# A change to a kernel

A Trainium2 kernel in raw Bass for eight cores. Each change is traced through the code before it is run; then its result is given, and at the end why.

## The inputs

From the reference program:

~~~python
kernel_name = 'mk_hybrid_d1_jaxref_r8_827d92'
~~~

The reference program's inputs, by name, type and shape, before any split over the cores:

~~~text
L0_attn_a_x: float32 [2, 1024, 128]
L0_attn_a_Wq: float32 [128, 128]
L0_attn_a_bq: float32 [128]
L0_attn_a_Wkd: float32 [128, 64]
L0_attn_a_bkd: float32 [64]
L0_attn_a_Wku: float32 [32, 256]
L0_attn_a_bku: float32 [256]
L0_attn_a_Wo: float32 [128, 128]
L0_attn_a_bo: float32 [128]
L0_attn_b_W_q: float32 [128, 128]
L0_attn_b_W_k: float32 [128, 128]
L0_attn_b_W_v: float32 [128, 128]
L0_attn_b_W_o: float32 [128, 128]
L0_attn_b_W_down_kv: float32 [128, 32]
L0_attn_b_W_up_k: float32 [32, 128]
L0_attn_b_W_up_v: float32 [32, 128]
L0_ffn_gate_w: float32 [64, 128]
L0_ffn_gate_bias: float32 [64]
L0_ffn_eg_w: float32 [64, 64, 128]
L0_ffn_eu_w: float32 [64, 64, 128]
L0_ffn_ed_w: float32 [64, 128, 64]
L0_ffn_sg_w: float32 [128, 128]
L0_ffn_su_w: float32 [128, 128]
L0_ffn_sd_w: float32 [128, 128]
~~~

## The kernel

This version passes the check below. Parts that the changes do not touch are left out, as marked.

~~~python
from contextlib import ExitStack
import concourse.bass as bass
from concourse import mybir
F32 = mybir.dt.float32
BF16 = mybir.dt.bfloat16
F16 = mybir.dt.float16
ALU = mybir.AluOpType
ACT = mybir.ActivationFunctionType
AX = mybir.AxisListType
U32 = mybir.dt.uint32
P = 128
B, T, C, H = 2, 1024, 128, 16
D = C // H
CORES = 8
KT = T // P
OWN = B * KT // CORES
PAIRS_OF_TILES = KT // OWN
HG = 4
NG = H // HG
BANK = 512
E, I, TOPK, GROUPS, TOPG = 64, 64, 6, 8, 4
PAIRS = E // 2
LAT = 32
EPS = 1e-5
XS, WS, HS = 16.0, 256.0, 16.0
QS = 16.0
TERMS = 3
LS = 4.0
LROWS = TERMS * LAT
DECAY = 0.01
BELOW = -1e30
ROWS1, PITCH1 = TERMS * D, 32
# ... lines 33 to 39 stand in the diff
    def __init__(self, nc, whole, scope, label, like=None):
        self.nc, self.whole, self.scope, self.label = nc, whole, scope, label
        self.sems, self.like = {}, like.sems if like else {}
    def sem(self, *names):
        for n in names:
            if n not in self.sems:
                self.sems[n] = self.like[n] if n in self.like else \
                    self.whole.enter_context(self.nc.semaphore(f"{n}_{self.label}"))
        made = [self.sems[n] for n in names]
        return made if len(made) > 1 else made[0]
    def sb(self, name, shape, dt):
        return self.scope.enter_context(self.nc.sbuf_tensor(f"{name}_{self.label}", shape, dt))
def clear_semaphores(sp, phases):
    numbers = sorted({s.num for ph in phases for s in ph.sems.values()})
    first = numbers[0]
    for n, after in zip(numbers, numbers[1:] + [None]):
        if after != n + 1:
            sp.sem_clear(range(first, n + 1))
            first = after
def kernel_program(nc, ins, spread, out):
    with ExitStack() as whole:
        def keep(s, shape, dt):
            return whole.enter_context(nc.sbuf_tensor(s, shape, dt))
        ps = whole.enter_context(nc.psum_tensor("ps", [P, 8 * BANK], F32))
        def bank(i, n=1):
            return ps[:, i * BANK:(i + n) * BANK]
        phases = {}
        def phase(label, scope, like=None):
            phases[label] = Phase(nc, whole, scope, label, phases.get(like))
            return phases[label]
        row = lambda a: a.rearrange("(o n) -> o n", o=1)
        first = {"ident": (ins["ident"], [P, P], F32), "factors": (ins["factors"], [P, 16], F32),
                 "wq": (ins["wq"], [P, NG, P], F32), "qk_bias": (ins["qk_bias"], [P, 4 * NG], F32),
                 "wkd": (ins["wkd"], [P, 2, LROWS], F32), "bkd": (ins["bkd"], [LROWS, 2], F32),
                 "wku": (ins["wku"], [LROWS, NG * P + C], F32),
                 "bv": (row(ins["bv"]).broadcast_to([P, C]), [P, C], F32)}
        later = {"ident_h": (ins["ident_h"], [P, P], F16),
                 "causal": (ins["causal"], [P, BANK], F32),
# ... lines 78 to 84 stand in the diff
                  "k_decay": (ins["k_decay"], [LROWS, 2, KPOS2 * P], F32),
                  "q_decay": (ins["q_decay"], [P, OWN * P], F32), "diagonal": (ins["diagonal"], [P, 7 * P], F32)}
        w = {key: keep(f"w_{key}", shape, dt) for group in (first, later) for key, (_, shape, dt) in group.items()}
        x_tok = keep("x_tok", [P, KT, C], F32)
        v_group = keep("v_group", [P, KT, NG, HG, 32], F32)
        wh = keep("wh", [P, PAIRS + 1, 3 * P], F16)
        wl = keep("wl", [P, PAIRS + 1, 3 * P], F16)
        first_loaded, later_loaded, second_loaded = (
            whole.enter_context(nc.semaphore(s)) for s in ("first_loaded", "later_loaded", "second_loaded"))
        attn_first = keep("attn_tok", [P, KT, NG, HG, D], F32)
        with ExitStack() as layer:
            def lb(s, shape, dt):
                return layer.enter_context(nc.sbuf_tensor(s, shape, dt))
            q_stack = lb("q_stack", [P, NG, HG, T], F16)
            k_stack = lb("k_stack", [P, NG, T], F16)
            with ExitStack() as scope:
                x_first = scope.enter_context(nc.sbuf_tensor("x_first", [P, KT, C], F32))
                xnT = scope.enter_context(nc.sbuf_tensor("xnT_1", [P, T], F32))
                q_flat = scope.enter_context(nc.sbuf_tensor("q_flat", [P, NG, T], F16))
                with ExitStack() as norm:
                    norm_phase(nc, phase("norm1", norm), x_first, KT, w, xnT, bank,
                               start=(ins["x"], ins["x_own_order"], x_tok, v_group, first_loaded,
                                      [(w[k], first[k][0]) for k in first], later_loaded,
                                      [(w[k], later[k][0]) for k in later]))
                project_first(nc, phase("project1", scope), w, xnT, v_group, q_flat, q_stack, k_stack, bank)
            with ExitStack() as scope:
                attention_phase(nc, phase("attention1", scope), CausalScores(w, q_stack, k_stack), w, v_group,
                                attn_first, bank, later=(later_loaded, len(later)),
                                aside=(ins["experts"], wh, wl, x_tok))
        w |= {key: keep(f"w_{key}", shape, dt) for key, (_, shape, dt) in second.items()}
        with ExitStack() as layer:
            xh, xl = (layer.enter_context(nc.sbuf_tensor(s, [P, T], F16)) for s in ("xh", "xl"))
            score = layer.enter_context(nc.sbuf_tensor("score", [P, KT, E], F32))
            with ExitStack() as scope:
                xnT = scope.enter_context(nc.sbuf_tensor("xnT_2", [P, T], F32))
# ... lines 120 to 126 stand in the diff
            def lb(s, shape, dt):
                return layer.enter_context(nc.sbuf_tensor(s, shape, dt))
            q_stack = lb("q_stack2", [P, STACKS2, PER2, OWN * P], F16)
            k_stack = lb("k_stack2", [P, STACKS2, KPOS2 * P], F16)
# ... lines 131 to 137 stand in the diff
                project_second(nc, phase("project2", scope, "project1"), w, xnT, v_group, q_flat, q_stack, keys, bank)
            with ExitStack() as scope:
                attention_phase(nc, phase("attention2", scope, "attention1"), DecayedScores(w, q_stack, k_stack), w, v_group,
                                attn_tok, bank, keys=keys)
            xh, xl = (lb(s, [P, OWN * P], F16) for s in ("xh2", "xl2"))
            score = lb("score2", [P, OWN, E], F32)
            with ExitStack() as scope:
                xnT = scope.enter_context(nc.sbuf_tensor("xnT_4", [P, OWN * P], F32))
# ... lines 146 to 152 stand in the diff
    width = per * P
    chunks = tiles // per
    ident = w["ident"]
    stats = ph.sb("stats", [P, tiles, 6], F32)
    mv = ph.sb("mv", [P, tiles, 2], F32)
    ve = ph.sb("ve", [P, 4, tiles], F32)
    xn = ph.sb("xn", [P, tiles, C], F32)
    if attention:
        attnT = ph.sb("attnT", [P, tiles * P], F32)
    (attn_turned, attn_ready, out_ps, added, stat_ready, var_ready, preset, rstd_ready, shift_ready, turned,
     xnT_ready, high_ready, logits_ps) = ph.sem(
        "attn_turned", "attn_ready", "out_ps", "added", "stat_ready", "var_ready", "preset", "rstd_ready",
        "shift_ready", "turned", "xnT_ready", "high_ready", "logits_ps")
    xn_ready = [ph.sem(f"xn_ready{k}") for k in range(chunks)]
    by_dve = range(1 if chunks > 1 else 0, chunks)
    if start:
        x_loaded = [ph.sem(f"x_loaded{k}") for k in range(chunks)]
    def some(k):
# ... lines 171 to 173 left out
    def chunk(k):
        return slice(k * width, (k + 1) * width)
    def columns(t):
        return slice(t % per * P, (t % per + 1) * P)
    with nc.Block() as block:
        if start:
            x_in, x_own_order, x_tok, v_group, first_loaded, first, later_loaded, later = start
            @block.sync
            def _(sp):
                x_tiles = x_in.rearrange("(t p) c -> p t c", p=P)
                for k in range(chunks):
                    sp.dma_start(x[:, part(k), :], x_tiles[:, part(k), :]).then_inc(x_loaded[k], 16)
                for dst, src in first:
                    sp.dma_start(dst.ap(), src).then_inc(first_loaded, 16)
                for dst, src in later:
                    sp.dma_start(dst.ap(), src).then_inc(later_loaded, 16)
                sp.dma_start(x_tok[:, :, :], x_own_order.rearrange("(t p) c -> p t c", p=P)).then_inc(later_loaded, 16)
        @block.vector
        def _(dve):
            def statistics(k):
                if attention:
                    dve.wait_ge(out_ps, k + 1)
                    rows = x[:, part(k), :].rearrange("p t c -> p (t c)")
                    nc.vector.tensor_tensor(rows, rows, bank(2 + k % 2)[:, 0:width], ALU.add).then_inc(added, 1)
                    dve.wait_ge(added, k + 1)
# ... lines 199 to 206 left out
                nc.vector.tensor_scalar(ve[:, 0, part(k)], mv[:, part(k), 1], EPS, None, ALU.add).then_inc(var_ready, 1)
            def normalise(k):
# ... lines 209 to 212 left out
                if k in by_dve:
                    dve.wait_ge(shift_ready, k + 1)
                    for t in some(k):
                        nc.vector.tensor_scalar(xn[:, t, :], x[:, t, :], ve[:, 2, t:t + 1], ve[:, 3, t:t + 1],
                                                ALU.mult, ALU.add).then_inc(xn_ready[k], 1)
# ... lines 218 to 240 left out
        def _(pe):
# ... lines 242 to 264 left out
            for t in range(tiles):
                pe.wait_ge(xn_ready[t // per], t % per + 1)
                nc.tensor.transpose(bank(4 + t // per)[:, columns(t)], xn[:, t, :], ident[:, :]).then_inc(turned, 1)
# ... lines 268 to 272 left out
        def _(act):
            if attention:
                for k in range(chunks):
                    act.wait_ge(attn_turned, k + 1)
                    nc.scalar.activation(attnT[:, chunk(k)], bank(k % 2)[:, 0:width], ACT.Copy).then_inc(attn_ready, 1)
# ... lines 278 to 285 left out
            for k in range(chunks):
                act.wait_ge(turned, per * (k + 1))
                nc.scalar.activation(xnT[:, chunk(k)], bank(4 + k)[:, 0:width], ACT.Copy).then_inc(xnT_ready, 1)
# ... lines 289 to 299 left out
def project_first(nc, ph, w, xnT, v_group, q_flat, q_stack, k_stack, bank):
    chunks = T // BANK
    per = BANK // P
# ... lines 303 to 310 left out
    RING = 4
    taken = ph.sb("high_of_low_rows", [P, RING, BANK], F16)
    (scaled, weight_high, weight_split, gelu_ps, gelu_ready, lat_ready, lat_taken, lat_split, qk_ps, taken_ready,
     stacked, v_ps, placed, cleared) = ph.sem(
# ... lines 315 to 318 left out
    def chunk(k):
        return slice(k * BANK, (k + 1) * BANK)
    with nc.Block() as block:
# ... lines 322 to 325 left out
        def _(sp):
            sp.wait_ge(cleared, 1)
            for g in range(NG):
                sp.wait_ge(stacked, (g + 1) * chunks)
                for h in range(HG):
                    rows = slice(PITCH1 * h, PITCH1 * (h + 1))
                    sp.dma_start(q_stack[rows, g, h, :], q_flat[rows, g, :]).then_inc(placed, 16)
            sp.wait_ge(placed, 16 * NG * HG)
        @block.tensor
        def _(pe):
# ... lines 336 to 339 left out
            pe.wait_ge(scaled, 2)
            for j, (o, g, k) in enumerate(jobs):
                if j >= RING:
                    pe.wait_ge(stacked, j - RING + 1)
# ... lines 344 to 358 left out
        def _(act):
# ... lines 360 to 366 left out
            act.wait_ge(scaled, 2)
            for j, (o, g, k) in enumerate(jobs):
# ... lines 369 to 373 left out
                if j >= RING:
                    act.wait_ge(stacked, j - RING + 1)
# ... lines 376 to 380 left out
        def _(dve):
            nc.vector.tensor_scalar(wq[:, :, :], w["wq"][:, :, :], QS, None, ALU.mult).then_inc(scaled, 1)
            nc.vector.tensor_scalar(bias[:, :], w["qk_bias"][:, :], QS, None, ALU.mult).then_inc(scaled, 1)
            dve.wait_ge(scaled, 2)
            dve.wait_ge(weight_high, 1)
            nc.vector.scalar_tensor_tensor(out=wku[:, :], in0=w["wku"][:, :], scalar=LS, in1=wku_high[:, :],
                                           op0=ALU.mult, op1=ALU.subtract).then_inc(weight_split, 1)
            for j, (o, g, k) in enumerate(jobs):
# ... lines 389 to 399 left out
                nc.vector.scalar_tensor_tensor(
                    out=stacks[o][:, g, chunk(k)], in0=bank(4 + j % RING),
                    scalar=bias[:, 2 * o * NG + g:2 * o * NG + g + 1], in1=taken[:, j % RING, :],
                    op0=ALU.add, op1=ALU.subtract).then_inc(stacked, 1)
# ... lines 404 to 410 left out
def project_second(nc, ph, w, xnT, v_group, q_flat, q_stack, keys, bank):
    chunks = T // BANK
    per = BANK // P
# ... lines 414 to 425 left out
    RING, TAKEN = 6, 3
    taken = ph.sb("k_high_of_low_rows", [P, TAKEN, BANK], F16)
    (kv_ps, kv_ready, lat_ps, raw_ready, plain_taken, plain_split, weight_high, weight_split, q_ps, value_ready,
     q_taken_ready, q_stacked, k_ps, k_taken_ready, k_stacked, v_ps, placed, cleared) = ph.sem(
# ... lines 430 to 432 left out
    side_ready, side_taken, side_split = ([ph.sem(f"{n}{c}") for c in range(len(pieces))]
# ... lines 434 to 437 left out
    def chunk(k):
        return slice(k * BANK, (k + 1) * BANK)
# ... lines 440 to 444 left out
    with nc.Block() as block:
        @block.sync
        def _(sp):
            sp.wait_ge(cleared, 1)
            sp.wait_ge(q_stacked, STACKS2)
            for h in range(PER2):
                rows = slice(PITCH2 * h, PITCH2 * (h + 1))
                sp.dma_start(q_stack[rows, :, h, :], q_flat[rows, :, :]).then_inc(placed, 16)
            sp.wait_ge(placed, 16 * PER2)
        @block.tensor
        def _(pe):
# ... lines 456 to 460 left out
            for k in range(chunks):
                nc.tensor.matmul(bank(k), w["b_wk"][:, :], xnT[:, chunk(k)], start=True, stop=False)
                nc.tensor.matmul(bank(k), w["b_wv"][:, :], xnT[:, chunk(k)], start=False, stop=True).then_inc(kv_ps, 1)
# ... lines 464 to 483 left out
        def _(act):
# ... lines 485 to 496 left out
            for k in range(chunks):
                act.wait_ge(kv_ps, k + 1)
                nc.scalar.activation(kv[:, chunk(k)], bank(k), ACT.Copy).then_inc(kv_ready, 1)
# ... lines 500 to 502 left out
                nc.scalar.activation(raw[:, chunk(k)], bank(k)[0:LROWS, :], ACT.Copy, scale=LS).then_inc(raw_ready, 1)
# ... lines 504 to 507 left out
            nc.scalar.activation(plain_high[:, :], raw[:, :], ACT.Copy, scale=low(LROWS, MSIDE)).then_inc(plain_taken, 1)
# ... lines 509 to 518 left out
        def _(dve):
            dve.wait_ge(weight_high, 1)
            nc.vector.scalar_tensor_tensor(out=wu[:, :, :], in0=w["b_wu"][:, :, :], scalar=LS, in1=wu_high[:, :, :],
                                           op0=ALU.mult, op1=ALU.subtract).then_inc(weight_split, 1)
            def query(s):
# ... lines 524 to 526 left out
                nc.vector.tensor_tensor(value[:, s % VALUES, :], bank(QB + s % VALUES)[:, 0:own], w["q_decay"][:, :],
                                        ALU.mult).then_inc(value_ready, 1)
            def decay(c):
# ... lines 530 to 532 left out
                nc.vector.tensor_tensor(sides[:, :, piece(c)],
                                        latents.rearrange("p (o n) -> p o n", o=1).broadcast_to([LROWS, 2, n]),
                                        w["k_decay"][:, :, piece(c)], ALU.mult).then_inc(side_ready[c], 1)
            def split(c):
                dve.wait_ge(side_taken[c], 1)
                nc.vector.tensor_tensor(sides3[:, :, piece(c)], sides[:, :, piece(c)], side_high[:, :, piece(c)],
                                        ALU.subtract).then_inc(side_split[c], 1)
# ... lines 540 to 555 left out
            for j, (s, c) in enumerate(jobs):
                dve.wait_ge(k_taken_ready, j + 1)
                nc.vector.tensor_tensor(k_stack[:, s, piece(c)], key_bank(j), taken[:, j % TAKEN, 0:pieces[c][1]],
                                        ALU.subtract).then_inc(k_stacked, 1)
# ... lines 560 to 565 left out
        def _(pool):
            def query(s):
                pool.wait_ge(q_taken_ready, s + 1)
                nc.gpsimd.tensor_tensor(q_flat[:, s, :], value[:, s % VALUES, :], q_taken[:, s % VALUES, :],
                                        ALU.subtract).then_inc(q_stacked, 1)
# ... lines 571 to 574 left out
            nc.gpsimd.tensor_tensor(plain3[:, :], raw[:, :], plain_high[:, :], ALU.subtract).then_inc(plain_split, 1)
            for s in range(2 * chunks, STACKS2):
                query(s)
class DecayedKeys:
    TAKEN = 3
# ... lines 580 to 595 left out
class CausalScores:
# ... lines 597 to 607 left out
    def units(self):
        half = KT // 2
        units = []
# ... lines 611 to 627 left out
class DecayedScores:
# ... lines 629 to 641 left out
    def units(self):
        units = []
# ... lines 644 to 653 left out
    def banks(self):
        own = OWN * P
        before = [(0, 0, 0, own, 0, 0, False), (1, 1, P, own, 0, 0, False)]
        after = [(KT, 0, 0, P, P, P, True), (KT + 1, 1, 0, own, own, own + P, True)]
        whole = [(j, j, 0, own) for j in range(OWN, KT)]
        def at(j, col):
# ... lines 660 to 662 left out
def attention_phase(nc, ph, scores, w, v_group, attn_tok, bank, later=None, aside=None, keys=None):
    ident = w["ident"]
    units, steps = scores.units(), scores.banks()
    QT = scores.query_tiles
    Q = QT * P
    NU, NS = len(units), len(steps)
# ... lines 669 to 683 left out
    if aside:
        experts, wh, wl, x_tok = aside
# ... lines 686 to 697 left out
    key_taken_ready = ph.sem("key_taken_ready")
    (slot_full, slot_free, st_full, exp_done, pv_done, o_ready, max_ready, inverse_ready, preset,
     raw_high, raw_times, raw_low, selected) = ph.sem(
        "slot_full", "slot_free", "st_full", "exp_done", "pv_done", "o_ready", "max_ready",
        "inverse_ready", "preset", "raw_high", "raw_times", "raw_low", "selected")
    moved = [ph.sem(f"moved_by_{e}") for e in ("dve", "pool")]
    max_loaded = [ph.sem(f"max_loaded{g}") for g in range(NG)]
    raw_loaded = [ph.sem(f"raw_loaded{b}") for b in range(2)]
# ... lines 706 to 735 left out
    passed, turn, turned = 0, None, 0
# ... lines 737 to 766 left out
    with nc.Block() as block:
        @block.sync
        def _(sp):
            if aside:
                def load(b):
                    if b >= 2:
                        sp.wait_ge(raw_low, b - 1)
# ... lines 774 to 777 left out
            for g in range(NG):
                sp.wait_ge(slot_free, number["MT", g, 0, 0] + 1)
                for h in range(HG):
                    sp.dma_start(scores.max_row(g, h), max_neg[h * QT:(h + 1) * QT, g, :]).then_inc(max_loaded[g], 16)
# ... lines 782 to 786 left out
        def _(pe):
            if later:
                pe.wait_ge(later[0], 16 * (later[1] + 1))
            for kind, g, a, b in order:
                if kind in ("S", "K", "MT", "ON"):
                    n = number[kind, g, a, b]
                    at = slot_bank(n)
                    if slots_before(n) > 0:
                        pe.wait_ge(slot_free, slots_before(n))
                if kind == "K":
                    s, c = keys.jobs(g)[a]
                    keys.product(at[:, 0:keys.pieces[c][1]], s, c).then_inc(slot_full, 1)
# ... lines 799 to 805 left out
                elif kind == "MT":
                    pe.wait_ge(max_ready, g + 1)
                    nc.tensor.transpose(at[0:MR, 0:P], row_max[:, :], ident[:, :]).then_inc(slot_full, 1)
# ... lines 809 to 841 left out
        def _(act):
# ... lines 843 to 856 left out
            for g in range(NG):
                for s in range(NS):
                    n = g * NS + s
                    width = sum(q1 - q0 for _, _, q0, q1, _, _, _ in steps[s])
# ... lines 861 to 872 left out
                    if aside and 0 <= b < BATCHES:
# ... lines 874 to 877 left out
                        else:
                            act.wait_ge(raw_times, b + 1)
                            nc.scalar.activation(next(halves_of(b)), raw[:, b % 2, :], ACT.Copy).then_inc(raw_high, 1)
# ... lines 881 to 885 left out
        def own_order(pool, g):
# ... lines 887 to 898 left out
            for j in range(1, n):
                nc.gpsimd.tensor_tensor(pair(attn_tok, g, j), kept(g, n - 1 + j), kept(g, 2 * n - 2 + j), ALU.add)
                nc.gpsimd.tensor_tensor(kept(g, j) if j < n - 1 else pair(attn_tok, g, 0), kept(g, j - 1), kept(g, j),
                                        ALU.add).then_inc(moved[1], 1)
                pool.wait_ge(moved[1], n * g + 1 + j)
        @block.vector
        def _(dve):
# ... lines 906 to 909 left out
            turns = 0
# ... lines 911 to 926 left out
            for n, (kind, g, a, b) in enumerate(slots):
                at = slot_bank(n)
                dve.wait_ge(slot_full, n + 1)
                if kind == "S":
                    h, places, width, table = units[a][1]
# ... lines 932 to 949 left out
                elif kind == "K":
# ... lines 951 to 954 left out
                    nc.vector.tensor_tensor(keys.k_stack[:, s, keys.piece(c)], at[:, 0:size],
                                            key_taken[:, job % keys.TAKEN, 0:size], ALU.subtract).then_inc(slot_free, 1)
# ... lines 957 to 959 left out
                else:
# ... lines 961 to 963 left out
                    dve.wait_ge(inverse_ready, turns)
                    nc.vector.tensor_tensor(
                        attn[:, a * o_tiles:(a + 1) * o_tiles, g, :, :], view[:, :, :, 0:D],
                        inverse[:, g, a, :, :].rearrange("p k (h o) -> p k h o", o=1).broadcast_to([P, o_tiles, HG, D]),
                        ALU.mult).then_inc(slot_free, 1)
# ... lines 969 to 972 left out
        def _(pool):
# ... lines 974 to 980 left out
            def split(b):
                high, low = halves_of(b)
                pool.wait_ge(raw_high, b + 1)
                nc.gpsimd.tensor_tensor(low, raw[:, b % 2, :], high, ALU.subtract).then_inc(raw_low, 1)
            def order_group(g):
                pool.wait_ge(slot_free, number["ON", g, O_BANKS - 1, 0] + 1)
                own_order(pool, g)
            if aside:
                pool.wait_ge(later[0], 16 * (later[1] + 1))
                nc.gpsimd.tensor_tensor(x_tok[:, :, :], x_tok[:, :, :],
                                        w["bo"][:, :].rearrange("p (o c) -> p o c", o=1).broadcast_to([P, KT, C]),
                                        ALU.add)
            for n in range(NG * NS):
                select(n)
                if aside:
                    if n % NS == LAG + 1 and n > NS:
                        order_group(n // NS - 1)
                    if n >= 3 and n % 2 and (n - 3) // 2 < BATCHES:
                        split((n - 3) // 2)
def split_product(nc, dst, high_w, low_w, high, low, first, last):
# ... lines 1001 to 1007 stand in the diff
    tokens = tiles * P
    SG, SE = 8 - TOPG, 8 - TOPK
    BIG = 1e30
    ident, ident_h = w["ident"], w["ident_h"]
    best = ph.sb("best", [P, tiles, GROUPS + SG], F32)
    best_left = ph.sb("best_left", [P, tiles, GROUPS + SG], F32)
    chosen = ph.sb("chosen", [P, tiles, GROUPS], F32)
    masked = ph.sb("masked", [P, tiles, E + SE], F32)
# ... lines 1016 to 1027 stand in the diff
    hh = ph.sb("hh", [P, RING, width], F16)
    hl = ph.sb("hl", [P, RING, width], F16)
# ... lines 1030 to 1052 stand in the diff
            if over:
                clear_semaphores(sp, over)
            if loads:
# ... lines 1056 to 1071 stand in the diff
                rows = out.rearrange("(t p) c -> p t c", p=P)
                for k in range(chunks):
                    sp.wait_ge(added, k + 1)
                    sp.dma_start(rows[:, per * k:per * (k + 1), :], x_tok[:, per * k:per * (k + 1), :])\
                        .then_inc(stored, 16)
                sp.wait_ge(stored, 16 * chunks)
        @block.tensor
        def _(pe):
            def product(dst, p, m, high, low, first, last):
                cols = slice(m * P, (m + 1) * P)
                return split_product(nc, dst, wh[:, p, cols], wl[:, p, cols], high, low, first, last)
            def down(u):
                p, k = units[u]
# ... lines 1085 to 1113 stand in the diff
                if u >= 2:
                    pe.wait_ge(silu_done, u - 1)
                product(bank(GATE + u % 2)[:, 0:width], p, 0, xh[:, chunk(k)], xl[:, chunk(k)], True, True)\
                    .then_inc(gate_ps, 1)
                if u >= 2:
                    pe.wait_ge(gated_done, u - 1)
                product(bank(UP + u % 2)[:, 0:width], p, 1, xh[:, chunk(k)], xl[:, chunk(k)], True, True)\
# ... lines 1121 to 1127 stand in the diff
                if u >= LAG:
# ... lines 1129 to 1134 stand in the diff
        @block.scalar
        def _(act):
            def high(u):
                act.wait_ge(hidden_done, u + 1)
                if u >= RING:
# ... lines 1140 to 1151 stand in the diff
                    .then_inc(y_ready, 1)
            for u, (p, k) in enumerate(units):
                act.wait_ge(gate_ps, u + 1)
                if u >= RING:
                    act.wait_ge(gated_done, u - RING + 1)
                nc.scalar.activation(act_g[:, u % RING, :], bank(GATE + u % 2)[:, 0:width], ACT.Silu,
                                     scale=1.0 / (XS * WS)).then_inc(silu_done, 1)
                if u == 2:
                    copy_weights(0)
                if u >= 1:
                    high(u - 1)
                if u % UNITS == TURN and k + 1 < chunks:
                    copy_weights(k + 1)
                if u % UNITS == LAG and k:
                    copy_sums(k - 1)
            high(NU - 1)
            copy_sums(chunks - 1)
        @block.vector
        def _(dve):
            links = 0
            def link(ins_):
                nonlocal links
                links += 1
                ins_.then_inc(step, 1)
                dve.wait_ge(step, links)
            def route(k):
                some = slice(per * k, per * (k + 1))
                in_chunk = range(per * k, per * (k + 1))
                link(nc.vector.tensor_tensor(
# ... lines 1181 to 1192 left out
                link(last)
                yield
                link(nc.vector.tensor_tensor(chosen[:, some, :], best_left[:, some, 0:GROUPS], best[:, some, 0:GROUPS],
                                             ALU.not_equal))
                for g in range(GROUPS):
                    e = E // GROUPS
                    last = nc.vector.tensor_tensor(
                        masked[:, some, g * e:(g + 1) * e], score[:, some, g * e:(g + 1) * e],
                        chosen[:, some, g:g + 1].broadcast_to([P, per, e]), ALU.mult)
                link(last)
                yield
                for t in in_chunk:
                    last = nc.vector.max(top[:, 1, t, :], masked[:, t, :])
                link(last)
                yield
                for t in in_chunk:
                    last = nc.vector.match_replace(left[:, t, :], top[:, 1, t, :], masked[:, t, :], -BIG)
                link(last)
                yield
                link(nc.vector.tensor_tensor(score[:, some, :], left[:, some, 0:E], masked[:, some, 0:E], ALU.not_equal))
                yield
                link(nc.vector.tensor_tensor(score[:, some, :], score[:, some, :], masked[:, some, 0:E], ALU.mult))
                yield
                link(nc.vector.tensor_reduce(total[:, 0, some], score[:, some, :], AX.X, ALU.add))
                link(nc.vector.tensor_scalar(total[:, 1, some], total[:, 0, some], 1e-8, None, ALU.add))
                link(nc.vector.reciprocal(total[:, 0, some], total[:, 1, some]))
                link(nc.vector.tensor_scalar(total[:, 1, some], total[:, 0, some], HS, None, ALU.mult))
                yield
# ... lines 1221 to 1231 stand in the diff
                nc.vector.scalar_tensor_tensor(out=gated[:, u % RING, :], in0=bank(UP + u % 2)[:, 0:width],
                                               scalar=HS / (XS * WS), in1=act_g[:, u % RING, :], op0=ALU.mult,
                                               op1=ALU.mult).then_inc(gated_done, 1)
                dve.wait_ge(gated_done, u + 1)
                if u >= RING:
                    dve.wait_ge(low_done, u - RING + 1)
                nc.vector.tensor_copy(hidden[:, u % RING, :], gated[:, u % RING, :]).then_inc(hidden_done, 1)
            def weighted(u):
                dve.wait_ge(up_ps, u + 1)
                dve.wait_ge(silu_done, u + 1)
                nc.vector.scalar_tensor_tensor(out=gated[:, u % RING, :], in0=bank(UP + u % 2)[:, 0:width],
# ... lines 1243 to 1267 stand in the diff
                    weighted(u)
                if u == 3 and k + 1 < chunks:
# ... lines 1270 to 1277 stand in the diff
            nc.gpsimd.memset(best[:, :, GROUPS:], BIG).then_inc(filled, 1)
            nc.gpsimd.memset(masked[:, :, E:], BIG).then_inc(filled, 1)
            for u in range(NU):
                pool.wait_ge(high_done, u + 1)
                if u >= RING:
                    pool.wait_ge(down_done, u - RING + 1)
                nc.gpsimd.tensor_tensor(hl[:, u % RING, :], hidden[:, u % RING, :], hh[:, u % RING, :], ALU.subtract)\
                    .then_inc(low_done, 1)
def kernel(**inputs):
    import numpy as np
    import concourse.bacc as bacc
    from concourse.bass_utils import run_bass_kernel_spmd
    def get(n):
        return np.asarray(inputs[n])
    def in_rows(a, heads, pitch, copies):
        a = a.reshape(a.shape[:-1] + (H // heads, heads, 1, D))
        a = np.concatenate([a] * copies, -2).reshape(a.shape[:-2] + (copies * D,))
        a = np.concatenate([a, np.zeros(a.shape[:-1] + (pitch - copies * D,), np.float32)], -1)
        return a.reshape(a.shape[:-3] + (H // heads, heads * pitch))
    def low_rows(kept, heads, pitch, copies):
        one = np.zeros((heads, pitch), np.float32)
# ... lines 1299 to 1305 left out
    shared["wkd"] = np.stack([np.concatenate([wkd[:, half]] * TERMS, 1) for half in (slice(LAT), slice(LAT, None))], 1)
# ... lines 1307 to 1311 left out
    def bias_rows(b, kept, top):
        rows = in_rows(b, HG, PITCH1, TERMS)
        rows.reshape(NG, HG, PITCH1)[:, :, ROWS1] = top
        low = np.where(low_rows(kept, HG, PITCH1, TERMS) > 0, rows, np.zeros_like(rows))
        return [rows, low]
    shared["qk_bias"] = np.concatenate(bias_rows(get("L0_attn_a_bq"), 1, 0.0) + bias_rows(bku[:C], 2, QS)).T
# ... lines 1318 to 1320 left out
    shared["b_wd"] = np.concatenate([get("L0_attn_b_W_down_kv")] * TERMS, 1)
    def one_side(side):
        rows = in_rows(get("L0_attn_b_W_up_k"), PER2, PITCH2 // 2, TERMS).reshape(LAT, STACKS2, PER2, PITCH2 // 2)
        pad = np.zeros((LAT, STACKS2, PER2, PITCH2), np.float32)
        pad[..., side * TERMS * D:(side + 1) * TERMS * D] = rows[..., :TERMS * D]
        return np.concatenate([pad.reshape(LAT, -1), get("L0_attn_b_W_up_v")], 1)
    shared["b_wu"] = np.concatenate([np.stack([one_side(0), one_side(1)], 1)] * TERMS)
    shared["gate_w"] = get("L0_ffn_gate_w").T
    shared["gate_bias"] = get("L0_ffn_gate_bias")
    def up(a, s):
        return np.concatenate([get(a).reshape(PAIRS, P, C), get(s)[None]]).transpose(0, 2, 1)
    down = np.concatenate([get("L0_ffn_ed_w").transpose(0, 2, 1).reshape(PAIRS, P, C), get("L0_ffn_sd_w").T[None]])
    experts = np.concatenate([up("L0_ffn_eg_w", "L0_ffn_sg_w"), up("L0_ffn_eu_w", "L0_ffn_su_w"), down], 2)
    shared["experts"] = experts.transpose(1, 0, 2).reshape(P, -1)
    eye = np.eye(P, dtype=np.float32)
    shared["ident"], shared["ident_h"] = eye, eye.astype(np.float16)
    at = np.arange(P)
    above = (at[None, :] > at[:, None]) * np.float32(BELOW)
    causal = np.zeros((P, BANK), np.float32)
    causal[:, BANK - P:] = above
    shared["causal"] = causal
# ... lines 1342 to 1348 stand in the diff
                              np.zeros((PITCH2 - ROWS2, len(before)))])
        return (QS * np.concatenate([one] * PER2)).astype(np.float32)
    feeds = []
    x = get("L0_attn_a_x")
    for core in range(CORES):
        b, own = divmod(core, PAIRS_OF_TILES)
        feed = dict(shared)
        places = list(range(PAIRS_OF_TILES))
        places[0], places[own] = places[own], places[0]
        n = OWN * P
        feed["x"] = x[b]
        feed["x_own_order"] = np.concatenate([x[b, j * n:(j + 1) * n] for j in places])
        t = np.concatenate([np.arange(j * n, (j + 1) * n) for j in places + [own]]) - float(own * n)
        before = np.concatenate([np.full(n, j <= own) for j in places] + [np.zeros(n)])
        sides = np.stack([before * np.exp(DECAY * np.minimum(t, n)), (1 - before) * np.exp(-DECAY * np.maximum(t, 0))])
        feed["k_decay"] = np.repeat(sides[None], LROWS, 0).astype(np.float32)
        q = np.arange(n, dtype=np.float64)
        feed["q_decay"] = side_rows(np.exp(-DECAY * q), np.exp(DECAY * q))
        factors = np.zeros((P, 16), np.float32)
# ... lines 1368 to 1378 left out
    ins = {key[3:]: nc.dram_tensor(key, a.shape, mybir.dt.from_np(a.dtype), kind="ExternalInput").ap()
           for key, a in feeds[0].items()}
    out = nc.dram_tensor("out_0", (OWN * P, C), F32, kind="ExternalOutput").ap()
    spread = nc.dram_tensor("routing_weights", (E, T), F32, kind="Internal").ap()
# ... lines 1383 to 1385 left out
~~~

## The check

Each version is built for the chip and then run in the instruction-level simulator with its race detector on. The run must end, and the outputs must be finite and agree with the reference within bounds. A version can fail by a data race, a semaphore race, a deadlock, NaN or inf, wrong values, a read of memory that it has not written, or a refusal by the build. The simulator fills memory that was never written with NaN and refuses most reads of bytes that still belong to an earlier tile.

## Change 1, to the kernel above

~~~diff
--- before.py
+++ after.py
@@ -33,7 +33,6 @@
 ROWS2, PITCH2 = 2 * TERMS * D, 64
 PER2 = P // PITCH2
 STACKS2 = H // PER2
-PICKED = 8
 WU2 = STACKS2 * P + C
 KPOS2 = KT + OWN
 class Phase:
@@ -78,7 +77,7 @@
                  "wo": (ins["wo"], [P, C], F32), "bo": (row(ins["bo"]).broadcast_to([P, C]), [P, C], F32),
                  "gate": (ins["gate_w"], [P, E], F32),
                  "gate_bias": (row(ins["gate_bias"]).broadcast_to([P, E]), [P, E], F32),
-                 "pick": (ins["pick"], [P, PICKED, P], F16)}
+                 "pick": (ins["pick"], [P, PAIRS, P], F16)}
         second = {"b_wk": (ins["b_wk"], [P, C], F32), "b_wv": (ins["b_wv"], [P, C], F32),
                   "b_wd": (ins["b_wd"], [P, LROWS], F32), "b_wq": (ins["b_wq"], [P, STACKS2, P], F32),
                   "b_wu": (ins["b_wu"], [LROWS, 2, WU2], F32), "b_wo": (ins["b_wo"], [P, C], F32),
@@ -120,7 +119,7 @@
                 norm_phase(nc, phase("norm2", scope), x_tok, KT, w, xnT, bank, halves=(xh, xl, score),
                            attention=(attn_first, w["wo"]))
             with ExitStack() as scope:
-                moe_phase(nc, phase("moe1", scope), w, x_tok, KT, xh, xl, score, wh, wl, bank, PICKED // 2, spread,
+                moe_phase(nc, phase("moe1", scope), w, x_tok, KT, xh, xl, score, wh, wl, bank,
                           loads=(second_loaded, [(w[k], second[k][0]) for k in second]),
                           over=[phases[n] for n in ("norm1", "project1", "attention1")])
         with ExitStack() as layer:
@@ -131,7 +130,7 @@
             attn_tok = lb("attn_tok2", [P, OWN, NG, HG, D], F32)
             keys = DecayedKeys(nc, w, lb("wu3", [LROWS, 2, WU2], F16), lb("sides3", [LROWS, 2, KPOS2 * P], F16), k_stack)
             with ExitStack() as scope:
-                xnT = scope.enter_context(nc.sbuf_tensor("xnT_3", [P, T], F32))
+                xnT = attn_first[:, :, :, :, :].rearrange("p t g h d -> p (t g h d)")
                 q_flat = scope.enter_context(nc.sbuf_tensor("q_flat2", [P, STACKS2, OWN * P], F16))
                 with ExitStack() as norm:
                     norm_phase(nc, phase("norm3", norm, "norm1"), x_tok, KT, w, xnT, bank)
@@ -146,7 +145,7 @@
                 norm_phase(nc, phase("norm4", scope), x_tok, OWN, w, xnT, bank, halves=(xh, xl, score),
                            attention=(attn_tok, w["b_wo"]))
             with ExitStack() as scope:
-                moe_phase(nc, phase("moe2", scope), w, x_tok, OWN, xh, xl, score, wh, wl, bank, PICKED, spread, out)
+                moe_phase(nc, phase("moe2", scope), w, x_tok, OWN, xh, xl, score, wh, wl, bank, out)
 LOGITS = 6
 def norm_phase(nc, ph, x, tiles, w, xnT, bank, halves=None, attention=None, start=None):
     per = min(4, tiles)
@@ -1001,7 +1000,7 @@
     nc.tensor.matmul(dst, high_w, low, start=first, stop=False)
     nc.tensor.matmul(dst, low_w, high, start=False, stop=False)
     return nc.tensor.matmul(dst, high_w, high, start=False, stop=last)
-def moe_phase(nc, ph, w, x_tok, tiles, xh, xl, score, wh, wl, bank, picked, spread, out=None, loads=None, over=()):
+def moe_phase(nc, ph, w, x_tok, tiles, xh, xl, score, wh, wl, bank, out=None, loads=None, over=()):
     per = min(4, tiles)
     width = per * P
     chunks = tiles // per
@@ -1016,12 +1015,9 @@
     left = ph.sb("left", [P, tiles, E + SE], F32)
     top = ph.sb("top", [P, 2, tiles, 8], F32)
     total = ph.sb("total", [P, 2, tiles], F32)
-    halves = ph.sb("weight_halves", [P, per, 2, E], F16)
-    comb = ph.sb("comb", [P, width], F16)
-    comb_rows = ph.sb("comb_rows", [E, tokens], F32)
+    halves = ph.sb("weight_halves", [P, tiles, 2, E], F16)
+    comb = ph.sb("comb", [P, tokens], F16)
     RING, LAG = 4, 3
-    WIDE = 4
-    wide = ph.sb("wide", [P, WIDE, width], F32)
     act_g = ph.sb("act_g", [P, RING, width], F32)
     gated = ph.sb("gated", [P, RING, width], F32)
     hidden = ph.sb("hidden", [P, RING, width], F32)
@@ -1030,23 +1026,32 @@
     yT = ph.sb("yT", [P, tokens], F32)
     ACC, GATE, UP, WEIGHT = 0, 2, 4, 6
     (filled, step, weights_ready, comb_ps, comb_ready, gate_ps, up_ps, weight_ps, silu_done, gated_done,
-     hidden_done, high_done, low_done, down_done, y_ready, turned, added, stored, rows_stored) = ph.sem(
+     hidden_done, high_done, low_done, down_done, y_ready, turned, added, stored) = ph.sem(
         "filled", "step", "weights_ready", "comb_ps", "comb_ready", "gate_ps", "up_ps", "weight_ps",
         "silu_done", "gated_done", "hidden_done", "high_done", "low_done", "down_done", "y_ready", "turned", "added",
-        "stored", "rows_stored")
-    wide_loaded = [ph.sem(f"wide_loaded{i}") for i in range(WIDE)]
+        "stored")
     order = [PAIRS] + list(range(PAIRS))
     units = [(p, k) for k in range(chunks) for p in order]
     NU, UNITS = len(units), len(order)
-    by_pick = [u for u, (p, k) in enumerate(units) if p < picked and k == 0]
-    by_load = [u for u, (p, k) in enumerate(units) if p < PAIRS and u not in by_pick]
+    picks = [u for u, (p, k) in enumerate(units) if p < PAIRS]
     EARLY_STEPS = 4
     TURN = UNITS // 2
     OUTPUT = LAG + 2
     def chunk(k):
         return slice(k * width, (k + 1) * width)
-    def weight_bank(u):
-        return bank(WEIGHT + (by_pick.index(u) + 1) % 2)[:, 0:width]
+    turns = []
+    for u in range(NU + 1):
+        if u == 2:
+            turns.append(("W", 0))
+        if u - 1 in picks:
+            turns.append(("P", u - 1))
+        if u % UNITS == TURN and u // UNITS + 1 < chunks:
+            turns.append(("W", u // UNITS + 1))
+        if u % UNITS == OUTPUT and u >= UNITS:
+            turns.append(("T", u // UNITS - 1))
+    turns.append(("T", chunks - 1))
+    def turn_bank(kind, n):
+        return bank(WEIGHT + turns.index((kind, n)) % 2)
     with nc.Block() as block:
         @block.sync
         def _(sp):
@@ -1056,16 +1061,6 @@
                 loaded, some = loads
                 for dst, src in some:
                     sp.dma_start(dst.ap(), src).then_inc(loaded, 16)
-            for n, u in enumerate(by_load):
-                p, k = units[u]
-                if n == 0 or k != units[by_load[n - 1]][1]:
-                    sp.wait_ge(comb_ready, k + 2)
-                    sp.dma_start(spread[:, chunk(k)], comb_rows[:, chunk(k)]).then_inc(rows_stored, 16)
-                    sp.wait_ge(rows_stored, 16 * (k + 1))
-                if n >= WIDE:
-                    sp.wait_ge(hidden_done, by_load[n - WIDE] + 1)
-                rows = spread[2 * p:2 * p + 2, chunk(k)].rearrange("e (o n) -> e o n", o=1)
-                sp.dma_start(wide[:, n % WIDE, :], rows.broadcast_to([2, I, width])).then_inc(wide_loaded[n % WIDE], 16)
             if loads:
                 sp.wait_ge(loaded, 16 * len(some))
             if out is not None:
@@ -1085,29 +1080,34 @@
                 pe.wait_ge(low_done, u + 1)
                 product(bank(ACC + k)[:, 0:width], p, 2, hh[:, u % RING, :], hl[:, u % RING, :], p == PAIRS,
                         p == PAIRS - 1).then_inc(down_done, 1)
+            def bank_free(kind, n):
+                at = turns.index((kind, n))
+                if at >= 2:
+                    before, m = turns[at - 2]
+                    if before == "P":
+                        pe.wait_ge(hidden_done, m + 1)
+                    elif before == "W":
+                        pe.wait_ge(comb_ready, m + 1)
+                    else:
+                        pe.wait_ge(added, m + 1)
             def turn_weights(k):
+                bank_free("W", k)
                 pe.wait_ge(weights_ready, k + 1)
-                if k == 0:
-                    turns = bank(WEIGHT + 1).bitcast(F16)
-                    for t in range(per):
-                        last = nc.tensor.transpose(turns[:, t * P:(t + 1) * P],
-                                                   halves[:, t].rearrange("p m e -> p (m e)"), ident_h[:, :])
-                    last.then_inc(comb_ps, 1)
                 for t in range(per):
-                    last = nc.tensor.transpose(bank(WEIGHT)[0:E, t * P:(t + 1) * P], score[:, per * k + t, :], ident[:, :])
+                    last = nc.tensor.transpose(turn_bank("W", k).bitcast(F16)[:, t * P:(t + 1) * P],
+                                               halves[:, per * k + t].rearrange("p m e -> p (m e)"), ident_h[:, :])
                 last.then_inc(comb_ps, 1)
             def pick(u):
-                n = by_pick.index(u)
-                if n < 2:
-                    pe.wait_ge(comb_ready, n + 1)
-                else:
-                    pe.wait_ge(hidden_done, by_pick[n - 2] + 1)
-                nc.tensor.matmul(weight_bank(u), w["pick"][:, units[u][0], :], comb[:, :], start=True, stop=True)\
+                p, k = units[u]
+                bank_free("P", u)
+                pe.wait_ge(comb_ready, k + 1)
+                nc.tensor.matmul(turn_bank("P", u)[:, 0:width], w["pick"][:, p, :], comb[:, chunk(k)], start=True, stop=True)\
                     .then_inc(weight_ps, 1)
             def turn_sums(k):
+                bank_free("T", k)
                 pe.wait_ge(y_ready, k + 1)
                 for t in range(per * k, per * (k + 1)):
-                    last = nc.tensor.transpose(bank(WEIGHT + k)[:, t % per * P:(t % per + 1) * P],
+                    last = nc.tensor.transpose(turn_bank("T", k)[:, t % per * P:(t % per + 1) * P],
                                                yT[:, t * P:(t + 1) * P], ident[:, :])
                 last.then_inc(turned, 1)
             for u, (p, k) in enumerate(units):
@@ -1121,7 +1121,7 @@
                     .then_inc(up_ps, 1)
                 if u == 2:
                     turn_weights(0)
-                if u - 1 in by_pick:
+                if u - 1 in picks:
                     pick(u - 1)
                 if u % UNITS == TURN and k + 1 < chunks:
                     turn_weights(k + 1)
@@ -1129,6 +1129,7 @@
                     down(u - LAG)
                 if u % UNITS == OUTPUT and k:
                     turn_sums(k - 1)
+            pick(NU - 1)
             for u in range(NU - LAG, NU):
                 down(u)
             turn_sums(chunks - 1)
@@ -1140,12 +1141,9 @@
                     act.wait_ge(down_done, u - RING + 1)
                 nc.scalar.activation(hh[:, u % RING, :], hidden[:, u % RING, :], ACT.Copy).then_inc(high_done, 1)
             def copy_weights(k):
-                if k == 0:
-                    act.wait_ge(comb_ps, 1)
-                    nc.scalar.activation(comb[:, :], bank(WEIGHT + 1).bitcast(F16)[:, 0:width], ACT.Copy)\
-                        .then_inc(comb_ready, 1)
-                act.wait_ge(comb_ps, k + 2)
-                nc.scalar.activation(comb_rows[:, chunk(k)], bank(WEIGHT)[0:E, 0:width], ACT.Copy).then_inc(comb_ready, 1)
+                act.wait_ge(comb_ps, k + 1)
+                nc.scalar.activation(comb[:, chunk(k)], turn_bank("W", k).bitcast(F16)[:, 0:width], ACT.Copy)\
+                    .then_inc(comb_ready, 1)
             def copy_sums(k):
                 act.wait_ge(down_done, UNITS * (k + 1))
                 nc.scalar.activation(yT[:, chunk(k)], bank(ACC + k)[:, 0:width], ACT.Copy, scale=1.0 / (HS * WS))\
@@ -1221,11 +1219,11 @@
                 scaled = nc.vector.tensor_tensor(
                     score[:, some, :], score[:, some, :],
                     total[:, 1, some].rearrange("p (t o) -> p t o", o=1).broadcast_to([P, per, E]), ALU.mult)
-                if k == 0:
-                    link(scaled)
-                    link(nc.vector.tensor_copy(halves[:, :, 0, :], score[:, some, :]))
-                    scaled = nc.vector.tensor_tensor(halves[:, :, 1, :], score[:, some, :], halves[:, :, 0, :], ALU.subtract)
-                scaled.then_inc(weights_ready, 1)
+                link(scaled)
+                link(nc.vector.tensor_copy(halves[:, some, 0, :], score[:, some, :]))
+                yield
+                nc.vector.tensor_tensor(halves[:, some, 1, :], score[:, some, :], halves[:, some, 0, :], ALU.subtract)\
+                    .then_inc(weights_ready, 1)
             def shared(u):
                 dve.wait_ge(up_ps, u + 1)
                 dve.wait_ge(silu_done, u + 1)
@@ -1243,25 +1241,21 @@
                                                scalar=1.0 / (XS * WS), in1=act_g[:, u % RING, :], op0=ALU.mult,
                                                op1=ALU.mult).then_inc(gated_done, 1)
                 dve.wait_ge(gated_done, u + 1)
-                if u in by_pick:
-                    dve.wait_ge(weight_ps, by_pick.index(u) + 1)
-                    weights = weight_bank(u)
-                else:
-                    n = by_load.index(u)
-                    dve.wait_ge(wide_loaded[n % WIDE], 16 * (n // WIDE + 1))
-                    weights = wide[:, n % WIDE, :]
+                dve.wait_ge(weight_ps, picks.index(u) + 1)
                 if u >= RING:
                     dve.wait_ge(low_done, u - RING + 1)
-                nc.vector.tensor_tensor(hidden[:, u % RING, :], weights, gated[:, u % RING, :], ALU.mult)\
+                nc.vector.tensor_tensor(hidden[:, u % RING, :], turn_bank("P", u)[:, 0:width], gated[:, u % RING, :], ALU.mult)\
                     .then_inc(hidden_done, 1)
             def add_sums(k):
                 dve.wait_ge(turned, k + 1)
                 rows = x_tok[:, per * k:per * (k + 1), :].rearrange("p t c -> p (t c)")
-                nc.vector.tensor_tensor(rows, rows, bank(WEIGHT + k)[:, 0:width], ALU.add).then_inc(added, 1)
+                nc.vector.tensor_tensor(rows, rows, turn_bank("T", k)[:, 0:width], ALU.add).then_inc(added, 1)
             for n, _ in enumerate(route(0)):
                 if n == EARLY_STEPS:
                     shared(0)
             for u, (p, k) in enumerate(units):
+                if u % UNITS == OUTPUT + 1 and k:
+                    add_sums(k - 1)
                 if u and p == PAIRS:
                     shared(u)
                 elif u:
@@ -1270,8 +1264,6 @@
                     steps = route(k + 1)
                 if 3 <= u < UNITS and k + 1 < chunks:
                     next(steps, None)
-                if u % UNITS == OUTPUT + 1 and k:
-                    add_sums(k - 1)
             add_sums(chunks - 1)
         @block.gpsimd
         def _(pool):
@@ -1342,7 +1334,7 @@
     diagonal = np.ones((P, 7 * P), np.float32)
     diagonal[:, 3 * P:4 * P] = np.exp(-2 * DECAY * np.maximum(0, at[None, :] - at[:, None]))
     shared["diagonal"] = diagonal
-    r, p, c = np.arange(P)[:, None, None], np.arange(PICKED)[None, :, None], np.arange(P)[None, None, :]
+    r, p, c = np.arange(P)[:, None, None], np.arange(PAIRS)[None, :, None], np.arange(P)[None, None, :]
     shared["pick"] = (r % E == 2 * p + c // I).astype(np.float16)
     def side_rows(before, after):
         one = np.concatenate([np.repeat(before[None], TERMS * D, 0), np.repeat(after[None], TERMS * D, 0),
~~~

### Trace

**Step 1. Hunks, in order.**
- `PICKED` is removed; `w["pick"]` becomes `[P, PAIRS, P]` F16, 8192 B per partition instead of 2048.
- Both `moe_phase` calls lose `picked, spread`. `xnT` of norm3/project2 becomes a view of `attn_first`.
- In `moe_phase`, `comb_rows`, `wide`, `rows_stored` and `wide_loaded` go; `halves` and `comb` cover all tiles.
- `turns` and `turn_bank` allot PSUM banks 6 and 7 alternately to W (weights), P (pick) and T (sums).
- SP loses the `spread` round trip.
- PE gains `bank_free`; every unit with p < PAIRS is picked; `pick(NU - 1)` follows the loop.
- ACT makes one `comb` copy per chunk.
- DVE: `route` splits every chunk and has one more `yield`; `weighted` always waits on `weight_ps`; `add_sums(k - 1)` moves to the front of the iteration.
- The host builds `pick` for PAIRS.

**Step 2. Space.** `pick` adds 6144 B everywhere. In moe1, `wide` (8192) and `comb_rows` (4096) go, while `halves` and `comb` each grow by 1024. In project2 the `xnT_3` view saves 4096, net +2048. The attention phases grow by the full 6144; their buffers stand in left-out lines, so that total cannot be formed. The Trainium skill's SBUF page gives about 208 KiB usable per partition. The printed kept buffers plus the attention1 stacks come to roughly 135 KiB, but this remains an unproved point.

**Step 3. Is `attn_first` dead when norm3 writes it?** Its shape `[P, 8, 4, 4, 8]` holds 1024 F32, equal to T, and is contiguous. Its printed reader is norm2, `attention=(attn_first, w["wo"])`; attention2 uses `attn_tok2`. Norm2 and moe1 are finished blocks before norm3. The writer is `nc.scalar.activation(xnT[:, chunk(k)], ...)`, a plain two-dimensional slice, before project2 reads. No overlap appears.

**Step 4. Turns in moe1.** per=4, chunks=2, UNITS=33, NU=66, TURN=16, OUTPUT=5. The list is W0=0, P1=1, P2=2, ..., P15=15, W1=16, P16=17, ..., P32=33, P34=34, ..., P37=37, T0=38, P38=39, ..., P65=66, T1=67. PE order: at u=2 W0 then P1; at u=16 P15 then W1; at u=38 P37, `down(35)`, T0; after the loop P65, downs, T1. Issue order equals list order, so "two entries back" is indeed the bank's previous occupant.

**Step 5. Bank reuse.**
- P2 (bank 6) follows W0: `comb_ready` ≥ 1, after ACT's read.
- P3 (bank 7) follows P1: `hidden_done` ≥ 2, after DVE's read in `weighted(1)`.
- W1 (16) follows P14: `hidden_done` ≥ 15. P17 (18) follows W1: `comb_ready` ≥ 2.
- T0 (38) follows P36: `hidden_done` ≥ 37. P39 (40) follows T0: `added` ≥ 1. T1 follows P64: `hidden_done` ≥ 65.

Each increment sits on the reading instruction. Of the turn banks, ACT reading W1 in bank 6 can overlap DVE only on bank 7. No collision remains.

**Step 6. Start-up cycle?** PE at u=2 needs `silu_done` ≥ 1 and `gated_done` ≥ 1; DVE supplies the latter by `shared(0)` inside `route(0)`. W0 needs `weights_ready` ≥ 1, at the end of `route(0)`, before any `weighted`. ACT reaches `copy_weights(0)` after silu(2), whose gate PE issued before W0, and `high(0)` needs only `shared(0)`. `weighted(1)` then gets P1. The chain moves.

**Step 7. Does W1 deadlock?** PE at u=16 waits `weights_ready` ≥ 2, while P16 comes only at u=17. Formerly `weighted(16)` could run from `wide`; now DVE stops there. So `route(1)` must finish within iterations 3 to 15, that is 13 `next` calls, iteration 15 included because P15 precedes W1.

Printed yields: after `best_left`, `masked`, `max`, `match_replace`, `not_equal`, the multiply, the totals, and the new one: 8. Finishing takes one further resume, so lines 1181 to 1192 may hold at most 4 yields. Those twelve lines must finish the opening operation, obtain `best` and fill `best_left`; operations each with link and yield would suggest about three. Then 11 yields, 12 resumes, finish at u=14. The exact count is not printed; the margin is one resume.

**Step 8. Rest of W1.** `copy_weights(1)` runs in ACT at u=16 after `high(15)`, which needs `weighted(15)`, possible through P15. `comb_ps` now rises once per chunk, matching `act.wait_ge(comb_ps, k + 1)`; it sits on the last transpose, and TensorE completes these in program order. PE at u=17 needs `gated_done` ≥ 16, met by `weighted(15)`.

**Step 9. T0 and the moved add.** `copy_sums(0)` in ACT at u=36 needs `down_done` ≥ 33, given at PE u=35. T0 at u=38 gets `y_ready`. P39 at u=40 needs `added` ≥ 1; DVE adds at the front of iteration 39, after `weighted(38)`, which P38 at PE u=39 feeds. In the old position, `weighted(39)` would have waited for P39; the move is what closes that loop.

**Step 10. Tail and moe2.** P65 is issued after the loop, before `down(63..65)`, and `weight_ps` reaches 64 = `picks.index(65) + 1`. In moe2, chunks=1: W0, P1..P32, T0 at 33, bank 7, after P31 (`hidden_done` ≥ 32). No W1 or early T0 is made. `added` then still drives SP's store.

**Step 11. Values and operands.** `halves` rows are m·64+e; `pick` selects `r % E == 2 * p + c // I`, so it sums high and low of the right expert. F16 high plus low keeps near-F32 precision for weights scaled by 16. The F16 transposes write 128 unit-step columns at even offsets, the aligned pairs the Trainium skill's PSUM page requires. `comb_ready` ≥ k+1 precedes each read; every copy-to-subtract step is linked.

**Step 12. Removed waits.** `rows_stored`, `wide_loaded` and SP's `hidden_done` waits guarded only buffers that are deleted or, like `spread`, no longer used. `hidden` reuse keeps `low_done`.

**Step 13. Forecast.** No race or cycle is established. The riskiest access is W1 into bank 6, closed by `pe.wait_ge(hidden_done, m + 1)` and by `route(1)` finishing before u=16. What remains open is the unseen yield count and the attention-phase space. A pass is expected.

Verdict before the run: it passes the check (chance of passing: 85 in 100).

### Result

The version passed the check.

## Why change 1 passed

A near version deadlocked:

~~~text
DeadlockException: Deadlock detected!
simulate(): machine quiescent with 5 timeline(s) still parked — deadlock:
  Core 0: DVE waits for PE, PE waits for DVE.
  Core 0: DVE is stuck at I-4330 (EventSemaphore, just before kernel.py:1247): weight_ps_moe1 (Sem178) is 37 and must be >= 38. PE I-3151 (Matmult, kernel.py:1104) would add 1, but comes 1 instruction after I-3150, where PE is stuck; 26 more instructions would add to it.
[cut]
~~~

From that version to this one:

~~~diff
--- before.py
+++ after.py
@@ -1255,4 +1255,6 @@
                     shared(0)
             for u, (p, k) in enumerate(units):
+                if u % UNITS == OUTPUT + 1 and k:
+                    add_sums(k - 1)
                 if u and p == PAIRS:
                     shared(u)
@@ -1263,6 +1265,4 @@
                 if 3 <= u < UNITS and k + 1 < chunks:
                     next(steps, None)
-                if u % UNITS == OUTPUT + 1 and k:
-                    add_sums(k - 1)
             add_sums(chunks - 1)
         @block.gpsimd
~~~

DVE could most easily have jammed at the point where the sums of chunk 0 take a turn in the pick banks. `turns` gives T0 index 38, so bank 6, and P39 index 40, the same bank. PE must therefore pass `pe.wait_ge(added, m + 1)` with `added` at 1 before P39. `add_sums(0)` supplies that count in iteration 39, the iteration whose `weighted(39)` needs P39. The rule comes from the code: DVE's program must reach `add_sums(k - 1)` before it waits for the pick that follows T in the same bank.

The near version had the call at the end of the iteration. Its message says DVE holds with `weight_ps_moe1` at 37 and needing 38. `picks.index(39) + 1` is 38, because `picks` skips units 0 and 33, so this is `weighted(39)`. PE is stuck at I-3150, one instruction before I-3151, which would add the 38th count. The message does not name PE's semaphore, but it says that PE waits for DVE; of the two waits in `pick(39)`, DVE counts only `added`, and ACT counts `comb_ready`. So I-3150 is the `added` wait.

Moving the call above `weighted(u)` breaks the cycle. T0 waits only for P36's `hidden_done` and for `y_ready`, and neither needs P39.

On a chip. No chip run of this version is shown, and a pass in the simulator leaves that open.

The trace in hindsight. The forecast was right. Step 9 decided it: it names P39, `added` ≥ 1 and the move that closes the loop, which the near version's counts 37 and 38 confirm. One figure is off. Step 2, "roughly 135 KiB": the printed kept buffers plus the attention1 stacks come to 134792 bytes, about 132 KiB. The other numbers recount as given. Step 7 rested on a guess at left-out lines ("would suggest about three" yields); the pass settles only that `route(1)` finished by iteration 15, so at most 12 yields in all. The pass also settles the space doubt of step 2.

To carry over. When a second kind of tenant joins a PSUM bank rotation, find the engine that frees each slot and check that its program reaches the freeing instruction before its own wait for the product that next takes that bank.
